# A change to a kernel

A Trainium2 kernel in raw Bass. Each change is traced through the code before it is run; then its result is given, and at the end why.

## The inputs

From the reference program:

~~~python
kernel_name = 'mk_adj_resnorm_d4_adj_r2_f11c4b'
~~~

The reference program's inputs, by name, type and shape:

~~~text
x: float32 [8, 1024, 64]
adj: float32 [8, 1024, 1024]
nodemask: float32 [8, 1024]
L0_gnn_t: float32 []
L0_gnn_W1: float32 [128, 64]
L0_gnn_b1: float32 [64]
L0_gnn_W2: float32 [64, 64]
L0_gnn_b2: float32 [64]
L0_gnn_E1: float32 [128, 64]
L0_gnn_be1: float32 [64]
L0_gnn_E2: float32 [64, 1]
L0_gnn_be2: float32 [1]
L1_gnn_weight: float32 [64, 64]
L1_gnn_bias: float32 [64]
L2_gnn_W_embed: float32 [64, 128]
L2_gnn_Wl: float32 [3, 128, 128]
L2_gnn_bl: float32 [3, 128]
L2_gnn_W_proj: float32 [128, 64]
L2_gnn_b_proj: float32 [64]
L3_gnn_W0: float32 [64, 128]
L3_gnn_b0: float32 [128]
L3_gnn_W1: float32 [128, 128]
L3_gnn_b1: float32 [128]
L3_gnn_W2: float32 [128, 128]
L3_gnn_b2: float32 [128]
L3_gnn_Wout: float32 [128, 64]
L3_gnn_bout: float32 [64]
~~~

## The kernel

This version passes the check below.

~~~python
from contextlib import ExitStack
import numpy as np
import concourse.bass as bass
from concourse import mybir
P = 128
B, N, D, HID = 8, 1024, 64, 128
CH = N // P
HALF = N // 2
HC = CH // 2
PAIRS = B // 2
SLOTS = CH // 2
EPS = 1e-5
F32 = mybir.dt.float32
F32R = mybir.dt.float32r
ALU = mybir.AluOpType
ACT = mybir.ActivationFunctionType
AX_X = mybir.AxisListType.X
EXACT = ["ones", "ident"]
SPLIT = ["w1b", "w1a", "dec0"]
WIDE = ["enc1", "enc2", "dec1", "dec2"]
NARROW = ["w2", "gcn", "proj", "dout"]
N_EXACT = len(EXACT) * P
N_SPLIT = N_EXACT + len(SPLIT) * P
N_WHOLE = len(WIDE) * P + len(NARROW) * D
HI_COL = {n: i * P for i, n in enumerate(EXACT + SPLIT + ["enc0"])}
WHOLE_COL = {n: i * P for i, n in enumerate(WIDE)}
WHOLE_COL |= {n: len(WIDE) * P + i * D for i, n in enumerate(NARROW)}
EMBED, ENC0, N_STAGE = N_SPLIT, N_SPLIT + P, N_SPLIT + 2 * P
BCOL = {"enc1": 0, "enc2": 128, "dec1": 256, "dec2": 384, "w2": 512, "gcn": 576, "proj": 640, "dout": 704,
        "tanh": 768, "enc0": 769, "dec0": 770}
N_BIAS = 771
DENSE_AT = {(k, s): (5, 22) for k in range(8) for s in range(2)}
DENSE_AT |= {(0, 0): (10, 18), (0, 1): (5, 16), (7, 1): (10, 10), (1, 0): (5, 16), (1, 1): (5, 16)}
XT_AT, X_TERM_AT = (12, 14), 28
LN_OF = {0: 0, 1: 1, 4: 2, 7: 3}
LIFT_OF = {2: 0, 5: 1}
MSG_OF = {2: 0, 3: 1, 5: 2, 6: 3}
LIFT_W = {2: "enc0", 5: "dec0"}
MSG_W = {2: "enc1", 3: "enc2", 5: "dec1", 6: "dec2"}
NODE_W = {1: "gcn", 4: "proj", 7: "dout"}
NARROW_K = (0, 1, 2, 5)
ORDER = [(k, s) for k in range(8) for s in range(2)]
FILLS = [(k, s) for k in (0, 1, 2, 5) for s in range(2)]
def graph_networks(nc: bass.Bass, x, adj_t, mask, weights, whole, biases, out):
    with ExitStack() as ctx:
        def sb(name, shape, dt=F32):
            return ctx.enter_context(nc.sbuf_tensor(name, shape, dt))
        def sem(name):
            return ctx.enter_context(nc.semaphore(name))
        def sems(name, n):
            return [sem(f"{name}{i}") for i in range(n)]
        a_hi = [sb(f"a_hi{s}", [P, CH, N], F32R) for s in range(2)]
        a_lo = [sb(f"a_lo{s}", [P, CH, N], F32R) for s in range(2)]
        raw = sb("raw", [P, CH, N])
        stat = [sb(f"stat{s}", [P, CH, 2 * HID], F32R) for s in range(2)]
        feat_hi = sb("feat_hi", [P, N], F32R)
        feat_lo = sb("feat_lo", [P, N], F32R)
        rows = [sb(f"rows{s}", [P, N]) for s in range(2)]
        work = [sb(f"work{s}", [P, N]) for s in range(2)]
        xn = [sb(f"xn{s}", [P, CH, D]) for s in range(2)]
        x_in = sb("x_in", [P, CH, D])
        spare = sb("spare", [P, CH, D])
        mk = [sb(f"mk{s}", [P, CH]) for s in range(2)]
        w_hi = sb("w_hi", [P, N_SPLIT + P], F32R)
        w_lo = sb("w_lo", [P, N_SPLIT + P - N_EXACT], F32R)
        w_whole = sb("w_whole", [P, N_WHOLE])
        bias = sb("bias", [P, N_BIAS])
        ln_s = sb("ln_s", [P, CH])
        ln_q = sb("ln_q", [P, CH])
        ln_d = sb("ln_d", [P, CH])
        idle = sb("idle", [P, 1])
        ln_r = sb("ln_r", [P, CH])
        eps = sb("eps", [P, 1])
        eps_set = sem("eps_set")
        table_loaded = sem("table_loaded")
        stage_w = raw[:, CH - 2:CH, :].rearrange("p c n -> p (c n)")
        y = [work[s][:, 0:HALF].rearrange("p (c d) -> p c d", d=D) for s in range(2)]
        sq = [work[s][:, HALF:N].rearrange("p (c d) -> p c d", d=D) for s in range(2)]
        agg = [ctx.enter_context(nc.psum_tensor(f"agg{s}", [P, N], F32)) for s in range(2)]
        den = [ctx.enter_context(nc.psum_tensor(f"den{s}", [P, N], F32)) for s in range(2)]
        w_loaded = sem("w_loaded")
        w_rounded = sem("w_rounded")
        w_product = sem("w_product")
        w_ready = sem("w_ready")
        whole_loaded = sem("whole_loaded")
        bias_loaded = sem("bias_loaded")
        x_loaded = sem("x_loaded")
        mask_loaded = sems("mask_loaded", 2)
        raw_loaded = sems("raw_loaded", SLOTS)
        out_stored = sem("out_stored")
        a_freed = sems("a_freed", 2)
        a_hi_ready = sems("a_hi_ready", SLOTS)
        a_lo_ready = sems("a_lo_ready", SLOTS)
        rows_added = sem("rows_added")
        bias_masked = sem("bias_masked")
        xb_ready = sems("xb_ready", 2)
        agg_done = sems("agg_done", 2)
        xt_done = sems("xt_done", 2)
        pre_done = sems("pre_done", 2)
        node_done = sems("node_done", 2)
        rows_done = sems("rows_done", 2)
        lift_done = sems("lift_done", 2)
        msg_done = sems("msg_done", 2)
        xt_ready = sems("xt_ready", 2)
        x_term_done = sems("x_term_done", 2)
        work_ready = sems("work_ready", 2)
        feat_hi_ready = sem("feat_hi_ready")
        feat_lo_ready = sem("feat_lo_ready")
        rows_ready = sems("rows_ready", 2)
        lifted = sems("lifted", 2)
        msg_biased = sems("msg_biased", 2)
        stat_hi_ready = sems("stat_hi_ready", 2)
        stat_ready = sems("stat_ready", 2)
        y_masked = sem("y_masked")
        y_done = sems("y_done", 2)
        ln_sum = sem("ln_sum")
        ln_centered = sem("ln_centered")
        ln_squared = sem("ln_squared")
        ln_sqsum = sem("ln_sqsum")
        ln_std = sem("ln_std")
        ln_rstd = sem("ln_rstd")
        ln_scaled = sem("ln_scaled")
        def begins(u):
            return isinstance(u, int) and u == 0
        def batch(s, u):
            return u * 2 + s
        def n_agg(k, h, u):
            return u * 16 + (2 * k + h + 1)
        def n_stat(k, h, u):
            return u * 16 + (2 * k + h + 1)
        def n_residual(k, u):
            return u * 4 + (LN_OF[k] + 1)
        def n_node(k, h, u):
            return u * 8 + (2 * LN_OF[k] + h + 1)
        def n_work(k, h, u):
            return u * 16 + (2 * k + h + 1)
        def n_half(h, u):
            return u * 2 + (h + 1)
        def n_lift(k, h, u):
            return u * 4 + (2 * LIFT_OF[k] + h + 1)
        def n_msg(k, h, u):
            return u * 8 + (2 * MSG_OF[k] + h + 1)
        def n_ln(k, s, h, u):
            return u * 16 + (4 * LN_OF[k] + 2 * s + h + 1)
        def n_fill(k, s, h, u):
            return u * (2 * len(FILLS)) + (2 * FILLS.index((k, s)) + h + 1)
        def cols(h):
            return slice(h * HALF, (h + 1) * HALF)
        def per_node(a, h=None):
            if h is None:
                return a.unsqueeze(2).to_broadcast([P, CH, D])
            return a[:, h * HC:(h + 1) * HC].unsqueeze(2).to_broadcast([P, HC, D])
        def per_feature(name):
            return bias[:, BCOL[name]:BCOL[name] + D].unsqueeze(1).to_broadcast([P, CH, D])
        def stat_hi(s, k, h):
            return stat[s][:, h * HC:(h + 1) * HC, 0:D if k in NARROW_K else HID]
        def stat_lo(s, k, h):
            w = D if k in NARROW_K else HID
            return stat[s][:, h * HC:(h + 1) * HC, w:2 * w]
        def half_of(a, h):
            return a[:, h * HC:(h + 1) * HC, :]
        def node_form(a, h):
            return a[:, cols(h)].rearrange("p (c n) -> p c n", n=HID)
        def first_x(s, u):
            return xn[1] if s == 1 and begins(u) else x_in
        block = ctx.enter_context(nc.Block())
        @block.sync
        def _(sp):
            def load_raw(s, u, first=None, slots=range(SLOTS)):
                b = batch(s, u)
                if first is None and slots[0] == 0:
                    sp.wait_ge(a_lo_ready[0], b)
                for j in first or slots:
                    if first is None:
                        sp.wait_ge(rows_added, (b - 1) * (CH - 1) + (2 * j + 1))
                        if j > 0:
                            sp.wait_ge(a_lo_ready[j], b)
                    sp.dma_start(raw[:, 2 * j:2 * j + 2, :], adj_t[b, :, 2 * j:2 * j + 2, :]).then_inc(raw_loaded[j], 16)
            def load_x(s, u, last_s=None, last_u=None):
                if last_s is not None:
                    sp.wait_ge(xb_ready[last_s], last_u * 4 + 1)
                    sp.wait_ge(stat_ready[last_s], n_stat(0, 1, last_u))
                sp.dma_start(first_x(s, u)[:], x[batch(s, u)]).then_inc(x_loaded, 16)
            def load_mask(s, u):
                if not begins(u):
                    sp.wait_ge(out_stored, (batch(s, u) - 1) * 16)
                sp.dma_start(mk[s][:], mask[batch(s, u)]).then_inc(mask_loaded[s], 16)
            def store(s, u):
                sp.wait_ge(ln_scaled, n_ln(7, s, 1, u))
                sp.dma_start(out[batch(s, u)], spare[:]).then_inc(out_stored, 16)
            load_x(0, 0)
            load_raw(0, 0, first=range(0, 1))
            sp.dma_start(stage_w[:, 0:N_STAGE], weights).then_inc(w_loaded, 16)
            load_raw(0, 0, first=range(1, SLOTS - 1))
            sp.wait_ge(w_ready, 1)
            load_raw(0, 0, first=range(SLOTS - 1, SLOTS))
            load_x(1, 0)
            load_raw(1, 0, slots=range(0, 1))
            sp.dma_start(bias[:], biases).then_inc(bias_loaded, 16)
            sp.dma_start(w_whole[:], whole).then_inc(whole_loaded, 16)
            load_raw(1, 0, slots=range(1, SLOTS))
            load_mask(0, 0)
            load_mask(1, 0)
            def pair(u, more):
                if more:
                    load_raw(0, u + 1)
                    load_x(0, u + 1, 1, u)
                store(0, u)
                if more:
                    load_x(1, u + 1, 0, u + 1)
                    load_mask(0, u + 1)
                    load_raw(1, u + 1)
                store(1, u)
                if more:
                    load_mask(1, u + 1)
            with sp.Fori(0, PAIRS - 1) as u:
                pair(u, True)
            pair(PAIRS - 1, False)
            sp.wait_ge(out_stored, 16 * B)
        @block.gpsimd
        def _(pool):
            def add_rows(s, u, j):
                b = batch(s, u)
                pool.wait_ge(raw_loaded[j], (b + 1) * 16)
                at = b * (CH - 1) + 2 * j
                if j == 0:
                    if not begins(u):
                        pool.wait_ge(lifted[s], u * 4)
                    nc.gpsimd.tensor_tensor(rows[s][:], raw[:, 0], raw[:, 1], ALU.add).then_inc(rows_added, 1)
                    return
                for c in range(2):
                    pool.wait_ge(rows_added, at - 1 + c)
                    nc.gpsimd.tensor_tensor(rows[s][:], rows[s][:], raw[:, 2 * j + c], ALU.add).then_inc(rows_added, 1)
            def residual0(s, u):
                if begins(u):
                    pool.wait_ge(bias_loaded, 16)
                pool.wait_ge(x_loaded, (batch(s, u) + 1) * 16)
                if not begins(u):
                    pool.wait_ge(y_done[s], u * 8)
                elif s == 1:
                    pool.wait_ge(stat_ready[1], n_stat(0, 1, 0))
                nc.gpsimd.tensor_tensor(xn[s][:], first_x(s, u)[:], per_feature("w2"), ALU.add).then_inc(xb_ready[s], 1)
            def take_batch(s, u):
                j = SLOTS - 1
                if s == 0:
                    for i in range(SLOTS):
                        add_rows(s, u, i)
                    residual0(s, u)
                if not begins(u):
                    pool.wait_ge(a_hi_ready[j], batch(s, u) + 1)
                    nc.gpsimd.tensor_tensor(a_lo[s][:, 2 * j:2 * j + 2], raw[:, 2 * j:2 * j + 2],
                                            a_hi[s][:, 2 * j:2 * j + 2].bitcast(F32), ALU.subtract).then_inc(a_lo_ready[j], 1)
                if s == 1:
                    residual0(s, u)
                    for i in range(SLOTS):
                        add_rows(s, u, i)
            def residual(s, u, k):
                if k > 0:
                    n = u * 4 + (2 * (LN_OF[k] - 1) + s + 1)
                    for r in range(2):
                        pool.wait_ge(mask_loaded[r], (u + 1) * 16)
                    pool.wait_ge(xb_ready[1 - s], n_residual(k, u) + s)
                    nc.gpsimd.tensor_tensor(spare[:], per_node(mk[s][:]), per_feature("proj" if k == 1 else "dout"),
                                            ALU.mult).then_inc(bias_masked, 1)
                    pool.wait_ge(bias_masked, n)
                pool.wait_ge(stat_ready[s], n_stat(k + 1, 1, u))
                term = per_feature("gcn") if k == 0 else spare[:]
                nc.gpsimd.tensor_tensor(xn[s][:], xn[s][:], term, ALU.add).then_inc(xb_ready[s], 1)
            take_batch(0, 0)
            take_batch(1, 0)
            def pair(u, more):
                for k in (0, 1, 4):
                    for s in range(2):
                        residual(s, u, k)
                if more:
                    for s in range(2):
                        take_batch(s, u + 1)
            with pool.Fori(0, PAIRS - 1) as u:
                pair(u, True)
            pair(PAIRS - 1, False)
        @block.scalar
        def _(act):
            def split_adj(s, u, freed, slots=range(SLOTS)):
                b = batch(s, u)
                for j in slots:
                    act.wait_ge(raw_loaded[j], (b + 1) * 16)
                    if freed is not None:
                        if j < SLOTS - 1:
                            act.wait_ge(a_freed[s], freed * (SLOTS - 1) + (j + 1))
                        else:
                            act.wait_ge(agg_done[s], n_agg(7, 1, freed))
                    nc.scalar.activation(a_hi[s][:, 2 * j:2 * j + 2], raw[:, 2 * j:2 * j + 2], ACT.Copy).then_inc(a_hi_ready[j], 1)
            def round_x(s, u, last):
                act.wait_ge(x_loaded, (batch(s, u) + 1) * 16)
                if last is not None:
                    act.wait_ge(agg_done[s], n_agg(7, 1, last))
                for h in range(2):
                    nc.scalar.activation(stat_hi(s, 0, h), half_of(first_x(s, u), h), ACT.Copy).then_inc(stat_hi_ready[s], 1)
            def fill(k, s, u):
                for h in range(2):
                    if k == 0:
                        act.wait_ge(x_term_done[s], n_half(h, u))
                    elif k == 1 and s == 0:
                        act.wait_ge(pre_done[1], n_half(h, u))
                    elif k == 1:
                        act.wait_ge(rows_done[0], n_half(h, u))
                    elif k == 2 and s == 0:
                        act.wait_ge(rows_done[1], n_half(h, u))
                    elif s == 1:
                        act.wait_ge(lift_done[0], n_lift(k, h, u))
                    else:
                        act.wait_ge(lift_done[1], n_lift(2, h, u))
                    if k == 1:
                        act.wait_ge(rows_added, (batch(s, u) + 1) * (CH - 1))
                        source = rows[s]
                    else:
                        act.wait_ge(agg_done[s], n_agg(k, h, u))
                        source = agg[s]
                    nc.scalar.activation(feat_hi[:, cols(h)], source[:, cols(h)], ACT.Copy).then_inc(feat_hi_ready, 1)
            def take_x_features(s, u):
                if s == 1:
                    for h in range(2):
                        act.wait_ge(pre_done[0], n_half(h, u))
                act.wait_ge(xt_done[s], u + 1)
                nc.scalar.activation(feat_hi[:], den[s][:], ACT.Copy).then_inc(xt_ready[s], 1)
            def take_aggregate(k, s, u):
                for h in range(2):
                    act.wait_ge(agg_done[s], n_agg(k, h, u))
                    nc.scalar.activation(work[s][:, cols(h)], agg[s][:, cols(h)],
                                         ACT.Copy if k == 1 else ACT.Relu).then_inc(work_ready[s], 1)
            def load_table(fn, loads):
                act.wait_ge(table_loaded, loads)
                nc.scalar.activation(idle[:], eps[:], fn).then_inc(table_loaded, 1)
            def norm(k, s, u):
                for h in range(2):
                    act.wait_ge(ln_centered, n_ln(k, s, h, u))
                    nc.scalar.activation(half_of(sq[s], h), half_of(y[s], h), ACT.Square).then_inc(ln_squared, 1)
                for h in range(2):
                    act.wait_ge(ln_sqsum, n_ln(k, s, h, u))
                    c = slice(h * HC, (h + 1) * HC)
                    nc.scalar.activation(ln_d[:, c], ln_q[:, c], ACT.Sqrt, bias=eps[:, 0:1], scale=1.0 / D).then_inc(ln_std, 1)
                if k < 7:
                    for h in range(2):
                        act.wait_ge(ln_scaled, n_ln(k, s, h, u))
                        nc.scalar.activation(stat_hi(s, k + 1, h), half_of(xn[s], h), ACT.Copy).then_inc(stat_hi_ready[s], 1)
            def finish(k, s, u):
                if k == 0:
                    load_table(ACT.Tanh, u * 4 + (2 * s + 1))
                    for h in range(2):
                        act.wait_ge(pre_done[s], n_half(h, u))
                        nc.scalar.activation(work[s][:, cols(h)], den[s][:, cols(h)], ACT.Tanh,
                                             bias=bias[:, BCOL["tanh"]:BCOL["tanh"] + 1]).then_inc(work_ready[s], 1)
                    load_table(ACT.Sqrt, u * 4 + (2 * s + 2))
                elif k in LIFT_OF:
                    fill(k, s, u)
                    for h in range(2):
                        act.wait_ge(lifted[s], n_lift(k, h, u))
                        nc.scalar.activation(work[s][:, cols(h)], work[s][:, cols(h)], ACT.Relu).then_inc(work_ready[s], 1)
                else:
                    take_aggregate(k, s, u)
                if k == 1:
                    fill(k, s, u)
                if k in MSG_OF:
                    for h in range(2):
                        act.wait_ge(msg_biased[s], n_msg(k, h, u))
                        nc.scalar.activation(stat_hi(s, k + 1, h), node_form(work[s], h), ACT.Copy).then_inc(stat_hi_ready[s], 1)
            def take_rows(s, u):
                for h in range(2):
                    act.wait_ge(rows_done[s], n_half(h, u))
                    nc.scalar.activation(rows[s][:, cols(h)], agg[s][:, cols(h)], ACT.Copy).then_inc(rows_ready[s], 1)
            act.wait_ge(eps_set, 1)
            nc.scalar.activation(idle[:], eps[:], ACT.Tanh).then_inc(table_loaded, 1)
            round_x(0, 0, None)
            split_adj(0, 0, None)
            take_x_features(0, 0)
            round_x(1, 0, None)
            split_adj(1, 0, None, range(0, 1))
            fill(0, 0, 0)
            split_adj(1, 0, None, range(1, 2))
            act.wait_ge(bias_loaded, 16)
            finish(0, 0, 0)
            take_x_features(1, 0)
            split_adj(1, 0, None, range(2, SLOTS))
            def pair(u, more):
                norm(0, 0, u)
                fill(0, 1, u)
                finish(0, 1, u)
                norm(0, 1, u)
                for k, s in ORDER[2:-2]:
                    finish(k, s, u)
                    if k in LN_OF:
                        norm(k, s, u)
                    if k == 1:
                        take_rows(s, u)
                finish(7, 0, u)
                norm(7, 0, u)
                if more:
                    round_x(0, u + 1, u)
                    split_adj(0, u + 1, u)
                finish(7, 1, u)
                if more:
                    round_x(1, u + 1, u)
                    split_adj(1, u + 1, u, range(0, 1))
                    take_x_features(0, u + 1)
                    split_adj(1, u + 1, u, range(1, 2))
                    fill(0, 0, u + 1)
                    split_adj(1, u + 1, u, range(2, SLOTS))
                    finish(0, 0, u + 1)
                    take_x_features(1, u + 1)
                norm(7, 1, u)
            with act.Fori(0, PAIRS - 1) as u:
                pair(u, True)
            pair(PAIRS - 1, False)
        @block.vector
        def _(dve):
            def split_adj(s, u, slots=range(SLOTS - 1)):
                b = batch(s, u)
                for j in slots:
                    dve.wait_ge(a_hi_ready[j], b + 1)
                    nc.vector.tensor_tensor(a_lo[s][:, 2 * j:2 * j + 2], raw[:, 2 * j:2 * j + 2],
                                            a_hi[s][:, 2 * j:2 * j + 2].bitcast(F32), ALU.subtract).then_inc(a_lo_ready[j], 1)
            def split_stat(s, u, k, source):
                for h in range(2):
                    dve.wait_ge(stat_hi_ready[s], n_stat(k, h, u))
                    nc.vector.tensor_tensor(stat_lo(s, k, h), source(h), stat_hi(s, k, h).bitcast(F32),
                                            ALU.subtract).then_inc(stat_ready[s], 1)
            def fill(k, s, u):
                for h in range(2):
                    dve.wait_ge(feat_hi_ready, n_fill(k, s, h, u))
                    nc.vector.tensor_tensor(feat_lo[:, cols(h)], (rows if k == 1 else agg)[s][:, cols(h)],
                                            feat_hi[:, cols(h)].bitcast(F32), ALU.subtract).then_inc(feat_lo_ready, 1)
            def add_row_bias(k, s, u):
                b = BCOL[LIFT_W[k]]
                for h in range(2):
                    if k == 2:
                        dve.wait_ge(rows_ready[s], n_half(h, u))
                    dve.wait_ge(lift_done[s], n_lift(k, h, u))
                    nc.vector.scalar_tensor_tensor(out=work[s][:, cols(h)], in0=rows[s][:, cols(h)], scalar=bias[:, b:b + 1],
                                                   in1=den[s][:, cols(h)], op0=ALU.mult, op1=ALU.add).then_inc(lifted[s], 1)
            def add_msg_bias(k, s, u):
                source = agg[s] if k in LIFT_OF else den[s]
                b = BCOL[MSG_W[k]]
                b_all = bias[:, b:b + HID].unsqueeze(1).to_broadcast([P, HC, HID])
                for h in range(2):
                    dve.wait_ge(msg_done[s], n_msg(k, h, u))
                    nc.vector.tensor_tensor(node_form(work[s], h), node_form(source, h), b_all, ALU.add).then_inc(msg_biased[s], 1)
                split_stat(s, u, k + 1, lambda h: node_form(work[s], h))
            def norm(k, s, u):
                source = [(agg if k == 0 else den)[s][:, h * HALF:h * HALF + HC * D].rearrange("p (c d) -> p c d", d=D) for h in range(2)]
                if k >= 4:
                    dve.wait_ge(mask_loaded[s], (u + 1) * 16)
                    for h in range(2):
                        dve.wait_ge(node_done[s], n_node(k, h, u))
                        nc.vector.tensor_tensor(half_of(y[s], h), source[h], per_node(mk[s], h), ALU.mult).then_inc(y_masked, 1)
                dve.wait_ge(xb_ready[s], n_residual(k, u))
                for h in range(2):
                    if k >= 4:
                        dve.wait_ge(y_masked, u * 8 + (4 * (LN_OF[k] - 2) + 2 * s + h + 2))
                        nc.vector.tensor_tensor(half_of(y[s], h), half_of(y[s], h), half_of(xn[s], h), ALU.add).then_inc(y_done[s], 1)
                    else:
                        dve.wait_ge(node_done[s], n_node(k, h, u))
                        nc.vector.tensor_tensor(half_of(y[s], h), source[h], half_of(xn[s], h), ALU.add).then_inc(y_done[s], 1)
                c = [slice(h * HC, (h + 1) * HC) for h in range(2)]
                for h in range(2):
                    dve.wait_ge(y_done[s], n_node(k, h, u))
                    nc.vector.tensor_reduce(ln_s[:, c[h]], half_of(y[s], h), AX_X, ALU.add).then_inc(ln_sum, 1)
                for h in range(2):
                    dve.wait_ge(ln_sum, n_ln(k, s, h, u))
                    nc.vector.scalar_tensor_tensor(out=half_of(y[s], h), in0=per_node(ln_s, h), scalar=-1.0 / D, in1=half_of(y[s], h),
                                                   op0=ALU.mult, op1=ALU.add).then_inc(ln_centered, 1)
                for h in range(2):
                    dve.wait_ge(ln_squared, n_ln(k, s, h, u))
                    nc.vector.tensor_reduce(ln_q[:, c[h]], half_of(sq[s], h), AX_X, ALU.add).then_inc(ln_sqsum, 1)
                if k == 7:
                    if s == 0:
                        dve.wait_ge(mask_loaded[1], (u + 1) * 16)
                    else:
                        dve.wait_ge(out_stored, batch(0, u) * 16 + 16)
                    for r in range(2):
                        dve.wait_ge(xb_ready[r], n_residual(7, u))
                for h in range(2):
                    dve.wait_ge(ln_std, n_ln(k, s, h, u))
                    nc.vector.reciprocal(ln_r[:, c[h]], ln_d[:, c[h]]).then_inc(ln_rstd, 1)
                for h in range(2):
                    dve.wait_ge(ln_rstd, n_ln(k, s, h, u))
                    nc.vector.tensor_tensor(half_of(spare if k == 7 else xn[s], h), half_of(y[s], h), per_node(ln_r, h),
                                            ALU.mult).then_inc(ln_scaled, 1)
                if k < 7:
                    split_stat(s, u, k + 1, lambda h: half_of(xn[s], h))
            def finish(k, s, u):
                if k in (1, 2, 5):
                    fill(k, s, u)
                if k in LIFT_OF:
                    add_row_bias(k, s, u)
                if k in MSG_OF:
                    add_msg_bias(k, s, u)
                if k in LN_OF:
                    norm(k, s, u)
            nc.vector.memset(eps[:], EPS).then_inc(eps_set, 1)
            nc.vector.memset(ln_s[:], 0.0).then_inc(y_masked, 1)
            dve.wait_ge(x_loaded, 16)
            split_stat(0, 0, 0, lambda h: half_of(first_x(0, 0), h))
            dve.wait_ge(w_loaded, 16)
            nc.vector.tensor_copy(w_hi[:, 0:N_SPLIT], stage_w[:, 0:N_SPLIT]).then_inc(w_rounded, 1)
            dve.wait_ge(w_rounded, 1)
            nc.vector.tensor_tensor(w_lo[:, 0:N_SPLIT - N_EXACT], stage_w[:, N_EXACT:N_SPLIT],
                                    w_hi[:, N_EXACT:N_SPLIT].bitcast(F32), ALU.subtract)
            dve.wait_ge(w_product, 1)
            nc.vector.tensor_copy(w_hi[:, N_SPLIT:N_SPLIT + P], den[1][:, 0:P]).then_inc(w_rounded, 1)
            dve.wait_ge(w_rounded, 2)
            nc.vector.tensor_tensor(w_lo[:, N_SPLIT - N_EXACT:], den[1][:, 0:P], w_hi[:, N_SPLIT:N_SPLIT + P].bitcast(F32),
                                    ALU.subtract).then_inc(w_ready, 1)
            split_adj(0, 0, range(SLOTS))
            dve.wait_ge(x_loaded, 32)
            split_stat(1, 0, 0, lambda h: half_of(first_x(1, 0), h))
            split_adj(1, 0, range(0, 1))
            fill(0, 0, 0)
            split_adj(1, 0, range(1, SLOTS))
            def pair(u, more):
                norm(0, 0, u)
                fill(0, 1, u)
                norm(0, 1, u)
                for k, s in ORDER[2:-1]:
                    finish(k, s, u)
                if more:
                    split_stat(0, u + 1, 0, lambda h: half_of(x_in, h))
                    split_adj(0, u + 1)
                    split_stat(1, u + 1, 0, lambda h: half_of(x_in, h))
                    split_adj(1, u + 1, range(0, 2))
                    fill(0, 0, u + 1)
                    split_adj(1, u + 1, range(2, SLOTS - 1))
                norm(7, 1, u)
            with dve.Fori(0, PAIRS - 1) as u:
                pair(u, True)
            pair(PAIRS - 1, False)
        @block.tensor
        def _(pe):
            def w(part, name):
                at = HI_COL[name] - (N_EXACT if part is w_lo else 0)
                return part[:, at:at + P]
            def feature_layer(target, terms, h, start=True, stop=True):
                for i, (wt, src) in enumerate(terms):
                    ins = nc.tensor.matmul(target[:, cols(h)], wt, src[:, cols(h)],
                                           start=(start and i == 0), stop=(stop and i == len(terms) - 1))
                return ins
            def split_terms(name):
                return [(w(w_hi, name), feat_hi), (w(w_hi, name), feat_lo), (w(w_lo, name), feat_hi)]
            def node_layer(target, s, name, width, h):
                at = WHOLE_COL[name]
                for i in range(HC):
                    c, out_at = h * HC + i, h * HALF + i * width
                    ins = nc.tensor.matmul(target[:, out_at:out_at + width], work[s][:, c * P:(c + 1) * P],
                                           w_whole[:, at:at + width], start=True, stop=True)
                return ins
            def first_dense(k, s, u):
                for h in range(2):
                    if k == 0:
                        pe.wait_ge(feat_lo_ready, n_fill(k, s, h, u))
                        feature_layer(den[s], split_terms("w1b"), h, start=False).then_inc(pre_done[s], 1)
                    elif k in LIFT_OF:
                        pe.wait_ge(feat_lo_ready, n_fill(k, s, h, u))
                        feature_layer(den[s], split_terms(LIFT_W[k]), h).then_inc(lift_done[s], 1)
                    elif k in MSG_OF:
                        pe.wait_ge(work_ready[s], n_work(k, h, u))
                        node_layer(den[s], s, MSG_W[k], HID, h).then_inc(msg_done[s], 1)
                    else:
                        pe.wait_ge(work_ready[s], n_work(k, h, u))
                        node_layer(den[s], s, NODE_W[k], D, h).then_inc(node_done[s], 1)
            def second_dense(k, s, u):
                for h in range(2):
                    if k == 0:
                        pe.wait_ge(work_ready[s], n_work(k, h, u))
                        node_layer(agg[s], s, "w2", D, h).then_inc(node_done[s], 1)
                    elif k == 1:
                        pe.wait_ge(feat_lo_ready, n_fill(k, s, h, u))
                        feature_layer(agg[s], [(w(w_hi, "ones"), feat_hi), (w(w_hi, "ones"), feat_lo)], h).then_inc(rows_done[s], 1)
                    elif k in LIFT_OF:
                        pe.wait_ge(work_ready[s], n_work(k, h, u))
                        node_layer(agg[s], s, MSG_W[k], HID, h).then_inc(msg_done[s], 1)
            def transpose_x(s):
                for c in range(CH):
                    ins = nc.tensor.matmul(den[s][:, c * P:(c + 1) * P], stat[s][:, c, 0:P], w(w_hi, "ident"), start=True, stop=True)
                ins.then_inc(xt_done[s], 1)
            def x_term(s, u):
                pe.wait_ge(xt_ready[s], u + 1)
                for h in range(2):
                    feature_layer(den[s], [(w(w_hi, "w1a"), feat_hi), (w(w_lo, "w1a"), feat_hi)], h, stop=False).then_inc(x_term_done[s], 1)
            def aggregate(k, s, u, start, stop):
                if k in NARROW_K:
                    terms = [(a_hi, slice(0, P)), (a_lo, slice(0, P))]
                else:
                    terms = [(a_hi, slice(0, P)), (a_hi, slice(P, 2 * P)), (a_lo, slice(0, P))]
                last = len(terms) - 1
                if k == 0:
                    steps = [(c, i, h) for c in range(CH) for i in range(len(terms)) for h in range(2)]
                else:
                    steps = [(c, i, h) for h in range(2) for c in range(CH) for i in range(len(terms))]
                for n, (c, i, h) in list(enumerate(steps))[start:stop]:
                    if n == 0 or (c == HC and i == 0 and h == 0):
                        pe.wait_ge(stat_ready[s], n_stat(k, c // HC, u))
                    if k == 2 and c == 0 and i == 0:
                        pe.wait_ge(rows_ready[s], n_half(h, u))
                    if k == 0 and c % 2 == 0 and i == 0 and h == 0:
                        pe.wait_ge(a_lo_ready[c // 2], batch(s, u) + 1)
                    src, at = terms[i]
                    ins = nc.tensor.matmul(agg[s][:, cols(h)], stat[s][:, c, at], src[s][:, c, cols(h)],
                                           start=(c == 0 and i == 0), stop=(c == CH - 1 and i == last))
                    if c == CH - 1 and i == last:
                        ins.then_inc(agg_done[s], 1)
                    elif k == 7 and h == 1 and c % 2 == 1 and i == last:
                        ins.then_inc(a_freed[s], 1)
            def stage(k, s, u, k0, s0, u0):
                first, second = DENSE_AT[k0, s0]
                aggregate(k, s, u, 0, first)
                first_dense(k0, s0, u0)
                if k == 0:
                    aggregate(k, s, u, first, XT_AT[s])
                    if s == 1:
                        pe.wait_ge(y_masked, u * 8 + 1)
                    transpose_x(s)
                    aggregate(k, s, u, XT_AT[s], max(second, XT_AT[s]))
                    second_dense(k0, s0, u0)
                    aggregate(k, s, u, max(second, XT_AT[s]), X_TERM_AT)
                    x_term(s, u)
                    aggregate(k, s, u, X_TERM_AT, None)
                else:
                    aggregate(k, s, u, first, second)
                    second_dense(k0, s0, u0)
                    aggregate(k, s, u, second, None)
            pe.wait_ge(w_loaded, 16)
            nc.tensor.matmul(den[1][:, 0:P], stage_w[:, EMBED:EMBED + P], stage_w[:, ENC0:ENC0 + P],
                             start=True, stop=True).then_inc(w_product, 1)
            pe.wait_ge(w_ready, 1)
            aggregate(0, 0, 0, 0, XT_AT[0])
            transpose_x(0)
            aggregate(0, 0, 0, XT_AT[0], X_TERM_AT)
            x_term(0, 0)
            aggregate(0, 0, 0, X_TERM_AT, None)
            pe.wait_ge(whole_loaded, 16)
            def pair(u, more):
                for (k0, s0), (k, s) in zip(ORDER, ORDER[1:]):
                    stage(k, s, u, k0, s0, u)
                if more:
                    stage(0, 0, u + 1, 7, 1, u)
                else:
                    first_dense(7, 1, u)
            with pe.Fori(0, PAIRS - 1) as u:
                pair(u, True)
            pair(PAIRS - 1, False)
def kernel(**inputs):
    import concourse.bacc as bacc
    from concourse.bass_utils import run_bass_kernel_spmd
    a = {k: np.asarray(v) for k, v in inputs.items()}
    def nodes(v):
        return np.ascontiguousarray(v.reshape(B, CH, P, -1).transpose(0, 2, 1, 3))
    def twice(v):
        return np.concatenate([v, v], axis=0)
    w1 = a["L0_gnn_W1"]
    parts = {
        "ones": np.ones((P, P), np.float32), "ident": np.eye(P, dtype=np.float32),
        "w1b": np.tile(w1[D:], (2, 2)), "w1a": np.tile(w1[:D], (2, 2)),
        "enc1": a["L2_gnn_Wl"][1], "enc2": a["L2_gnn_Wl"][2],
        "dec0": twice(a["L3_gnn_W0"]), "dec1": a["L3_gnn_W1"], "dec2": a["L3_gnn_W2"],
        "w2": np.concatenate([a["L0_gnn_W2"], np.zeros_like(a["L0_gnn_W2"])]), "gcn": twice(a["L1_gnn_weight"]),
        "proj": a["L2_gnn_W_proj"], "dout": a["L3_gnn_Wout"],
    }
    embed = a["L2_gnn_W_embed"].T
    weights = np.concatenate([parts[n] for n in EXACT + SPLIT] + [embed, embed, a["L2_gnn_Wl"][0]], axis=1)
    whole = np.concatenate([parts[n] for n in WIDE + NARROW], axis=1)
    along = [a["L2_gnn_bl"][1], a["L2_gnn_bl"][2], a["L3_gnn_b1"], a["L3_gnn_b2"],
             a["L0_gnn_b2"], a["L1_gnn_bias"], a["L2_gnn_b_proj"], a["L3_gnn_bout"]]
    down = [np.tile(a["L0_gnn_b1"], 2), a["L2_gnn_bl"][0], a["L3_gnn_b0"]]
    biases = np.concatenate([np.tile(np.concatenate(along), (P, 1)), np.stack(down, axis=1)], axis=1)
    arrays = {
        "x": nodes(a["x"]),
        "adj_t": nodes(a["adj"].transpose(0, 2, 1)),
        "mask": np.ascontiguousarray(a["nodemask"].reshape(B, CH, P).transpose(0, 2, 1)),
        "weights": np.ascontiguousarray(weights),
        "whole": np.ascontiguousarray(whole),
        "biases": np.ascontiguousarray(biases),
    }
    nc = bacc.Bacc("TRN2", target_bir_lowering=False, num_devices=1, dynamic_dma_scratch_size=1024)
    aps = {n: nc.dram_tensor(n, v.shape, mybir.dt.from_np(v.dtype), kind="ExternalInput").ap() for n, v in arrays.items()}
    out = nc.dram_tensor("out", (B, P, CH, D), F32, kind="ExternalOutput").ap()
    graph_networks(nc, aps["x"], aps["adj_t"], aps["mask"], aps["weights"], aps["whole"], aps["biases"], out)
    r = run_bass_kernel_spmd(nc, [arrays], core_ids=[0])
    return np.ascontiguousarray(r.results[0]["out"].transpose(0, 2, 1, 3)).reshape(B, N, D)
~~~

## The check

Each version is built for the chip and then run in the instruction-level simulator with its race detector on. The run must end, and the outputs must be finite and agree with the reference within bounds. A version can fail by a data race, a semaphore race, a deadlock, NaN or inf, wrong values, a read of memory that it has not written, or a refusal by the build. The simulator fills memory that was never written with NaN and refuses most reads of bytes that still belong to an earlier tile.

## Change 1, to the kernel above

~~~diff
--- before.py
+++ after.py
@@ -30,7 +30,7 @@
         "tanh": 768, "enc0": 769, "dec0": 770}
 N_BIAS = 771
 DENSE_AT = {(k, s): (5, 22) for k in range(8) for s in range(2)}
-DENSE_AT |= {(0, 0): (10, 18), (0, 1): (5, 16), (7, 1): (10, 10), (1, 0): (5, 16), (1, 1): (5, 16)}
+DENSE_AT |= {(0, 0): (8, 18), (0, 1): (5, 16), (7, 1): (10, 10), (1, 0): (5, 16), (1, 1): (5, 16)}
 XT_AT, X_TERM_AT = (12, 14), 28
 LN_OF = {0: 0, 1: 1, 4: 2, 7: 3}
 LIFT_OF = {2: 0, 5: 1}
@@ -379,8 +379,8 @@
             split_adj(1, 0, None, range(1, 2))
             act.wait_ge(bias_loaded, 16)
             finish(0, 0, 0)
+            split_adj(1, 0, None, range(2, SLOTS))
             take_x_features(1, 0)
-            split_adj(1, 0, None, range(2, SLOTS))
             def pair(u, more):
                 norm(0, 0, u)
                 fill(0, 1, u)
@@ -393,10 +393,12 @@
                     if k == 1:
                         take_rows(s, u)
                 finish(7, 0, u)
+                if more:
+                    split_adj(0, u + 1, u, range(0, 2))
                 norm(7, 0, u)
                 if more:
                     round_x(0, u + 1, u)
-                    split_adj(0, u + 1, u)
+                    split_adj(0, u + 1, u, range(2, SLOTS))
                 finish(7, 1, u)
                 if more:
                     round_x(1, u + 1, u)
@@ -520,11 +522,14 @@
                 norm(0, 0, u)
                 fill(0, 1, u)
                 norm(0, 1, u)
-                for k, s in ORDER[2:-1]:
+                for k, s in ORDER[2:-2]:
                     finish(k, s, u)
                 if more:
+                    split_adj(0, u + 1, range(0, 2))
+                norm(7, 0, u)
+                if more:
                     split_stat(0, u + 1, 0, lambda h: half_of(x_in, h))
-                    split_adj(0, u + 1)
+                    split_adj(0, u + 1, range(2, SLOTS - 1))
                     split_stat(1, u + 1, 0, lambda h: half_of(x_in, h))
                     split_adj(1, u + 1, range(0, 2))
                     fill(0, 0, u + 1)
~~~

### Trace

1. Hunks in order:
   - `DENSE_AT[(0, 0)]` goes from (10, 18) to (8, 18). In stage (0,1), PE issues `first_dense(0,0)` after 8 steps of `aggregate(0,1)`. It touches den[0], `pre_done[0]`, `feat_lo_ready`.
   - Scalar prologue: `split_adj(1, 0, None, range(2, SLOTS))` now precedes `take_x_features(1, 0)`. It touches a_hi[1] slots 2 and 3, raw, feat_hi, `xt_ready[1]`.
   - Scalar pair: slots 0 and 1 of `split_adj(0, u+1, u)` move before `norm(7,0,u)`; slots 2 and 3 stay after `round_x(0,u+1,u)`.
   - Vector pair: the loop ends at `ORDER[2:-2]`. `split_adj(0,u+1,range(0,2))` comes next, then an explicit `norm(7,0,u)`, then `split_stat`, then slot 2.

2. Is any work lost or doubled? CH=8, so SLOTS=4. ORDER has 16 entries, and `[2:-2]` ends at (6,1). The old loop also took (7,0), for which vector `finish` reduces to `norm`, because 7 is in LN_OF only. The new explicit norm stands outside `if more`, so the last pair keeps it. Vector slots are {0,1} and {2}, the old `range(SLOTS-1)`; slot 3 remains with Pool. Scalar slots are {0,1} and {2,3}. Every semaphore gets the same count per pair.

3. PE split point 8. For k=0 there are 2 terms and 2 halves, so 4 steps per c: steps 0-7 are c=0,1 and step 8 opens c=2. The wait `pe.wait_ge(a_lo_ready[c // 2], ...)` for slot 1 formerly stood before `first_dense(0,0)` and now follows it. Did it protect den[0] or the features? `first_dense` has its own `feat_lo_ready >= n_fill(0,0,h,u)`: at u=0 these are 1 and 2, at u=2 they are 33 and 34. Vector raises that after `feat_hi_ready`, which Scalar raises only after `x_term_done[0]` and `agg_done[0]`. The operands and the earlier partial in den[0] are covered. The matmul uses `start=False`, and x_term opened both banks of den[0] with start. Transposes go to den[1], so no new start falls into den[0] between.

4. Could `first_dense` now wait on something PE issues later? The fill needs x_term(0) and all of aggregate(0,0), both issued in the previous stage. In the prologue, Scalar runs slot 0 of batch 1, the fill, then slot 1; Vector likewise fills before slot 1. In the steady loop Vector splits slots 0 and 1 and then fills; those need raw, not PE steps 8 and 9. The move removes a wait ahead of the dense step and adds none.

5. Work[0] reuse: `finish(0,0)` writes tanh into work[0] after `pre_done[0]`. The old y[0] and sq[0] readers are in `norm(7,0,u)` on Vector, and Scalar's own Square there reads y[0]. They precede `split_stat(0,u+1,...)`, whose `stat_ready[0]` PE awaits before aggregate(0,0,u+1). Those Vector operations are also tied by `ln_rstd` and `ln_scaled`. Store waits on `ln_scaled`, and the next `load_x(1,...)` sits behind it. The slot-1 wait, which now follows `first_dense(0,0)`, was not needed for that.

6. Prologue swap on Scalar. Can slots 2 and 3 of batch 1 arrive without `xt_ready[1]`? `load_raw(1,0,slots=range(1,SLOTS))` needs `rows_added >= 2j+1` (5, 7) and `a_lo_ready[j] >= 1`. Pool's first `take_batch` gives 7 adds, and Vector's `split_adj(0,0,range(SLOTS))` gives every a_lo slot. Neither uses x features of batch 1. `freed` is None, so no PE wait applies. a_hi[1] slots 2 and 3 are first-time writes.

7. PE in the prologue: steps 8-13, transpose_x(1) under `y_masked >= 1` (the memset), steps 14-17, second_dense(0,0), 18-27, then x_term(1). Step 16 needs slot 2 and step 24 needs slot 3; both now come sooner. second_dense needs the tanh from `finish(0,0,0)`, which still precedes both. x_term waits `xt_ready[1] >= 1`; Scalar reaches it after the splits, and `xt_done[1]` came at step 14. No cycle forms. feat_hi is still overwritten only after `pre_done[0]` reached 1 and 2. Den[1] is not rewritten before `xt_ready[1]`.

8. Early a_hi[0] slots in the pair. Is stage (7,0) still reading them? Scalar waits `a_freed[0] >= 3u + j + 1`: at u=0, 1 and 2; at u=1, 4 and 5; at u=2, 7 and 8. PE raises it at k=7, h=1, c=1,3,5 on the last term, a_lo, so both arrays' reads for those c are over; h=0 was finished before. `finish(7,0)` has additionally waited `agg_done[0]` for both halves. The Trainium skill's tensor page has matmuls complete in program order, so these counts cover earlier ones.

9. Early a_lo[0] on Vector: `a_hi_ready[j] >= b+1`, with b=2u+2, so 3, 5, 7. Scalar raises that only after the a_freed wait, so a_lo is covered as well. Operands stay two SBUF tensors and an SBUF output, all from partition 0.

10. Does this form a deadlock with `norm(7,0,u)`? Vector now waits on Scalar's slots 0 and 1 before that norm. Scalar needs stage (7,0) from PE and its own earlier work, which together need Vector through (6,1), already issued. It also needs `raw_loaded[0,1] >= 16(2u+3)`. Sync issues `load_raw(0,u+1)` first in its pair, before `store(0,u)`, which waits for that norm. Its waits are a_lo of batch 2u+1 and `rows_added` 7(2u+1)+2j+1, from Pool's take_batch(1,u), long before. At u=0, batch 1 was split in the prologue. No edge returns to norm(7,0).

11. Could an earlier `a_lo_ready[0]` release raw, stat or PSUM too soon? `load_raw(1,u+1)` stands behind store(0,u) and behind `load_x`'s wait on `stat_ready[0] >= n_stat(0,1,u+1)`, and it keeps `rows_added`. PE's aggregate(0,0,u+1) first waits `stat_ready[0]`, raised after norm(7,0) read den[0]. So transpose_x(0) at step 12 cannot meet that read. Pool's xn write still waits `y_done[0] >= 8(u+1)`; its slot 3 waits `a_hi_ready[3]`.

12. Semaphore writers are unchanged: a_hi_ready by Scalar alone; a_lo_ready[0..2] by Vector; slot 3 hands over from Vector to Pool as before. Thresholds are the same numbers. The ln_* chain order (7,0) then (7,1) holds on both engines. Square and Sqrt in `norm(7,0)` do not touch a_hi.

13. Weighing: nothing found fails. The riskiest new access is the early overwrite of a_hi[0] and a_lo[0] slots 0 and 1 before norm(7,0), closed by `act.wait_ge(a_freed[s], freed * (SLOTS - 1) + (j + 1))` and the agg_done waits before it. The riskiest new blocking edge is Vector waiting ahead of norm(7,0), closed by Sync loading raw before its store. The forecast is a pass.

Verdict before the run: it passes the check (chance of passing: 92 in 100).

### Result

The version failed with a data race.

~~~text
RaceCondition: Single-core race (core 0)
READ(stat0) without proper synchronization with prior op WRITE(stat0) which is DVE instruction #180, but this READ is only synchronized with DVE instructions through #179.
Prior Instruction I-1605 : DVE TensorTensor wait:S[stat_hi_ready0]>=R[DVE_tmp_1602] out=[dt.float32r@stat0_set+1088:[[2048, 128], [256, 4], [1, 64]]] in=[dt.float32@x_in_set+256:[[512, 128], [1, 256]], dt.float32@stat0_set+1024:[[2048, 128], [256, 4], [1, 64]]] op=AluOpType.subtract  update:S[stat_ready0]++1
Current Instruction I-3042 :  PE Matmult out=[dt.float32@den0_set+512:[[1024, 128], [1, 128]]] in=[dt.float32r@w_hi_set+128:[[768, 128], [1, 128]], dt.float32r@stat0_set+1024:[[2048, 128], [1, 128]]] start_tensor_calc=True stop_tensor_calc=True tile_size=(128, 128) tile_position=(0, 0) 
~~~

## Trying a fix

The PE read of stat0+1024 into den0+512 is `transpose_x(0)` at c=4, columns 1024-1151. DVE's write at 1088 (4*256+64) is `split_stat`'s h=1 low half. PE has seen DVE only through #179. In `aggregate`, stat half 1 is awaited at c=4, step 16, but the transpose stands at step 12 and reads all eight chunks. Step 8's `a_lo_ready[1]` wait used to cover it, since Vector issued both `split_stat` halves before `split_adj(0, u + 1)`. The hoisted Vector line `split_adj(0, u + 1, range(0, 2))` raises that count before `norm(7, 0, u)` and `split_stat`. The transpose needs its own wait for `n_stat(0, 1, u)`. Inside `transpose_x` it serves all calls, including the two still covered only by a_lo order, and keeps the early splits.

~~~diff
--- before.py
+++ after.py
@@ -583,5 +583,6 @@
                         pe.wait_ge(work_ready[s], n_work(k, h, u))
                         node_layer(agg[s], s, MSG_W[k], HID, h).then_inc(msg_done[s], 1)
-            def transpose_x(s):
+            def transpose_x(s, u):
+                pe.wait_ge(stat_ready[s], n_stat(0, 1, u))
                 for c in range(CH):
                     ins = nc.tensor.matmul(den[s][:, c * P:(c + 1) * P], stat[s][:, c, 0:P], w(w_hi, "ident"), start=True, stop=True)
@@ -623,5 +624,5 @@
                     if s == 1:
                         pe.wait_ge(y_masked, u * 8 + 1)
-                    transpose_x(s)
+                    transpose_x(s, u)
                     aggregate(k, s, u, XT_AT[s], max(second, XT_AT[s]))
                     second_dense(k0, s0, u0)
@@ -638,5 +639,5 @@
             pe.wait_ge(w_ready, 1)
             aggregate(0, 0, 0, 0, XT_AT[0])
-            transpose_x(0)
+            transpose_x(0, 0)
             aggregate(0, 0, 0, XT_AT[0], X_TERM_AT)
             x_term(0, 0)
~~~

The new threshold, 16u+2, counts Vector's second `split_stat` half, which itself waits for Scalar's rounding, so both parts of every chunk are covered. Neither engine needs the transpose to reach that increment: `round_x(0, u + 1, u)` precedes `finish(7, 1, u)`, so no cycle forms. No count changes. The remaining risk is another access once covered by the late a_lo counts; den[0], work[0] and raw each keep a separate wait. A pass is expected. Chance of passing: 92 in 100.

The patched version passed the check.

The pass confirms that the missing order was stat half 1 before the transpose; the patched version was not run on a chip. The added wait cures the fault and keeps the early splits. PE now needs half 1 at step 12 instead of step 16 in `stage(0, 0, ...)`, which the old order also required. The other two calls are not covered by a_lo order alone, as the try says. PE's `w_ready` wait also covers the prologue call, and its `feat_lo_ready` waits in `first_dense(0, 0, u)` also cover `transpose_x(1)`, because Vector raises both after the matching `split_stat`. The wait adds no order that those calls lacked.

## Why change 1 failed

A wait at n=0 for half 0 licenses no read of half 1; a block that reads every chunk must be ordered after the writes of both halves, by `stat_ready` or by another count raised after them. The rule comes from the code and the message. In the passing kernel, PE's `a_lo_ready[0]` wait at step 0 already gave that order, because Vector raised it after both subtracts. The Trainium skill's architecture overview calls unsynchronised access a real hazard, so a chip could transpose stale values of half 1. These would be `stat_lo`, as reported. How often timing would hide it was not measured.

The trace in hindsight. Step 11 went wrong. It asked whether an earlier `a_lo_ready[0]` releases "raw, stat or PSUM too soon", then answered for raw and for PSUM: "raised after norm(7,0) read den[0]. So transpose_x(0) at step 12 cannot meet that read." For stat it gave nothing beyond that `stat_ready[0]` wait, which is `n_stat(k, c // HC, u)` with c=0 and so covers half 0 alone, while `transpose_x` loops `for c in range(CH)`.

Steps 8 and 9 checked what the early slots overwrite, and only step 11 asked what their earlier increments might release, without following half 1 of stat to the transpose. Step 13 ranked the a_hi and a_lo overwrites as riskiest and missed this read.

The recounted thresholds in steps 3, 6, 8, 9 and 10 hold. For batch 1, `split_stat(1, ...)` still precedes `split_adj(1, ...)`, so `transpose_x(1)` had cover even without the patch.

To carry over. When an incrementing instruction moves ahead of others on its queue, list every reader that relied on that count to cover those others. For a block reading all chunks, check that the waits before it cover every half, not just the first.
